# A change to a kernel

A Trainium2 kernel in raw Bass. Each change is traced through the code before it is run; then its result is given, and at the end why.

## The inputs

From the reference program:

~~~python
kernel_name = 'mk_adaln_ffn_d2_seqx_r8_da0e74'
~~~

The reference program's inputs, by name, type and shape:

~~~text
x: float32 [128, 32, 128]
fside_BxS_0: float32 [128, 32]
cond_1024: float32 [128, 128]
L0_ffn_gate_weight: float32 [8, 128]
L0_ffn_gate_bias: float32 [8]
L0_ffn_up_weights: float32 [8, 64, 128]
L0_ffn_down_weights: float32 [8, 128, 64]
L0_ffn_shared_up_weight: float32 [256, 128]
L0_ffn_shared_down_weight: float32 [128, 256]
L1_cond_Wz: float32 [256, 128]
L1_cond_bz: float32 [128]
L1_cond_Wr: float32 [256, 128]
L1_cond_br: float32 [128]
L1_cond_Wh: float32 [256, 128]
L1_cond_bh: float32 [128]
L1_cond_Wp: float32 [128, 128]
L1_cond_bp: float32 [128]
L1_ffn_ln1_w: float32 [128]
L1_ffn_ln1_b: float32 [128]
L1_ffn_w_qkv: float32 [128, 384]
L1_ffn_w_proj: float32 [128, 128]
L1_ffn_ln2_w: float32 [128]
L1_ffn_ln2_b: float32 [128]
L1_ffn_gate_w: float32 [128, 8]
L1_ffn_gate_b: float32 [8]
L1_ffn_w1: float32 [8, 128, 512]
L1_ffn_w2: float32 [8, 512, 128]
~~~

## The kernel

This version passes the check below. Parts that the changes do not touch are left out, as marked.

~~~python
import concourse.bass as bass
from concourse import mybir
from contextlib import ExitStack
F32 = mybir.dt.float32
BF16 = mybir.dt.bfloat16
I32 = mybir.dt.int32
ALU = mybir.AluOpType
ACT = mybir.ActivationFunctionType
AX = mybir.AxisListType
P = 128
B, N, D = 128, 32, 128
T = B * N
G = T // P
BG = P // N
MU, TOL, EPS, ITERS = 0.1, 1e-9, 1e-12, 31
HALF = G // 2
HB = HALF * BG
class Memory:
    def __init__(self, nc, ctx):
        self.nc, self.ctx = nc, ctx
    def sb(self, name, shape, dt=F32):
        return self.ctx.enter_context(self.nc.sbuf_tensor(name, shape, dt))
    def ps(self, name, shape, dt=F32):
        return self.ctx.enter_context(self.nc.psum_tensor(name, shape, dt))
    def sem(self, name):
        return self.ctx.enter_context(self.nc.semaphore(name))
class Chain:
    def __init__(self, eng, sem, start=0):
        self.eng, self.sem, self.n = eng, sem, start
    def step(self, ins):
        ins.then_inc(self.sem, 1)
        self.n = self.n + 1
        self.eng.wait_ge(self.sem, self.n)
def high_halves(t):
    return t[:].bitcast(BF16).rearrange("p k (m two) -> p k m two", two=2)[:, :, :, 1]
def constants(nc, mem, keep):
    ident = keep.sb("ident", [P, P])
# ... lines 38 to 42 left out
    ident_b = keep.sb("ident_b", [P, P], BF16)
    made = mem.sem("const_made")
    with nc.Block() as block:
        @block.gpsimd
        def _(pool):
# ... lines 48 to 57 left out
            for t, width in ((same_batch, N), (own_batch, 1)):
                v = t[:].rearrange("p (b n) -> p b n", n=width)
                c.step(g.memset(t[:], 1.0))
                c.step(g.affine_select(out=v, in_=v, compare_op=ALU.is_ge, fill=0.0, base=0,
                                       pattern=[[-N, BG], [0, width]], channel_multiplier=1))
                c.step(g.affine_select(out=v, in_=v, compare_op=ALU.is_ge, fill=0.0, base=N - 1,
                                       pattern=[[N, BG], [0, width]], channel_multiplier=-1))
    return ident, ident_b, same_batch, own_batch, ones, neg_tol, rounds
def sinkhorn(nc, io, consts, K, KT, u_last, v_last, early, x_n, zeros, sorted_x, cleared):
    ident, ident_b, same_batch, own_batch, ones, neg_tol, rounds = consts
    with ExitStack() as ctx:
        mem = Memory(nc, ctx)
# ... lines 70 to 85 left out
        still = mem.sb("still", [1, 2, ITERS])
# ... lines 87 to 98 left out
        Kv = K[:].rearrange("p (g m) -> p g m", m=D)
        KTv = KT[:].rearrange("p (b n) -> p b n", n=N)
        with nc.Block() as block:
            @block.sync
            def _(sp):
                sp.dma_start(KT[:], io["x_t"]).then_inc(s["xt_in"], 16)
                sp.dma_start(Kv, xv).then_inc(s["x_in"], 16)
                sp.dma_start(c_t[:], io["cond_t"]).then_inc(s["cr_in"], 16)
                sp.dma_start(r_t[:], io["r_t"]).then_inc(s["cr_in"], 16)
                sp.dma_start(early.wx[:], io["gru_wx"].rearrange("(g p) d -> p g d", p=P)).then_inc(early.gru_in, 16)
                sp.dma_start(early.wh[:], io["gru_wh"].rearrange("(g p) d -> p g d", p=P)).then_inc(early.gru_in, 16)
                sp.dma_start(early.wp[:], io["gru_wp"]).then_inc(early.gru_in, 16)
                sp.dma_start(early.bias[:], io["gru_b"]).then_inc(early.gru_in, 16)
                sp.dma_start(early.h_in[:], io["cond_t"]).then_inc(early.gru_in, 16)
# ... lines 113 to 124 stand in the diff
                nc.scalar.activation(KT[:], KT[:], ACT.Exp, scale=-1.0 / MU).then_inc(s["kt_exp"], 1)
                act.wait_ge(s["x_in"], 16)
                nc.scalar.activation(K[:], K[:], ACT.Exp, scale=-1.0 / MU).then_inc(s["k_exp"], 1)
                act.wait_ge(s["k_scaled"], 1)
                nc.scalar.copy(ktp[:, 0, :], KT[:]).then_inc(s["part1"], 1)
                act.wait_ge(s["k_scaled"], 2)
                nc.scalar.copy(kp[:, 0, :], K[:]).then_inc(s["part1"], 1)
            @block.tensor
            def _(pe):
                pe.wait_ge(s["ksum_ready"], 1)
                nc.tensor.matmul(ps_v[0][:, 0:B], ones[:], ktsum[:], start=True, stop=True).then_inc(s["sums_mm"], 1)
                pe.wait_ge(s["ksum_ready"], 2)
                nc.tensor.matmul(ps_v[1][:, 0:G], same_batch[:], ksum[:], start=True, stop=True).then_inc(s["sums_mm"], 1)
# ... lines 138 to 255 left out
        with nc.Block() as block:
            @block.tensor
            def _(pe):
                nc.tensor.matmul(ps_v[0][0:1, 0:ITERS], ones[:, 0:1], moved[:], start=True, stop=True).then_inc(s["overs"], 1)
            @block.vector
            def _(dve):
                v = nc.vector
                c = Chain(dve, s["kdone"])
                dve.wait_ge(s["overs"], 1)
                c.step(v.tensor_scalar(still[:, 0, :], ps_v[0][0:1, 0:ITERS], 0.0, float(2 * ITERS), ALU.is_gt, ALU.mult))
                c.step(v.tensor_tensor(still[:, 1, :], still[:, 0, :], rounds[:], ALU.add))
                c.step(v.tensor_reduce(stop[:], still[:, 1, :], AX.X, ALU.min))
                c.step(v.tensor_scalar(stop_i[:], stop[:], float(ITERS), None, ALU.min))
# ... lines 269 to 283 stand in the diff
        pair_lo = mem.sb("pair_lo", [P, 2 * G, 2])
        best = mem.sb("best", [P, 2 * G])
        second = mem.sb("second", [P, 2 * G])
        third = mem.sb("third", [P, 2 * G])
        gmask = mem.sb("gmask", [P, G, 2])
        eq = mem.sb("eq", [P, G, E])
# ... lines 290 to 509 stand in the diff
                            hidden(p)
                        else:
                            output(p)
                def from_x(t):
                    if t % STEPS == 0:
                        pe.wait_ge(y_read, t // STEPS + 1)
                    if t >= 1:
                        pe.wait_ge(z_done, t)
# ... lines 518 to 531 stand in the diff
                        h = h_in[:]
                    else:
                        pe.wait_ge(y_done, t)
# ... lines 535 to 603 stand in the diff
                            dve.wait_ge(h_done, q)
                        h = h_in[:]
                    else:
                        dve.wait_ge(y_done, t)
                        h = ys[:, t - 1, :]
                    tt(rh[:], gate[:, R, :], h, ALU.mult).then_inc(rh_done, 1)
                    dve.wait_ge(z_done, t + 1)
                    c.step(tt(zh[:], gate[:, Z, :], h, ALU.mult))
                    c.step(tt(kept[:], h, zh[:], ALU.subtract))
# ... lines 613 to 620 stand in the diff
        self.mean = mem.sb(name + "_mean", [P, N])
        self.var = mem.sb(name + "_var", [P, N])
        self.a = mem.sb(name + "_a", [P, N])
        self.root = mem.sb(name + "_root", [P, N])
        self.rstd = mem.sb(name + "_rstd", [P, N])
# ... lines 626 to 633 left out
        c.step(v.scalar_tensor_tensor(out=self.var[:], in0=self.var[:], scalar=1.0 / D, in1=self.a[:],
                                      op0=ALU.mult, op1=ALU.add))
# ... lines 636 to 642 left out
TC = 4
CHUNKS = N // TC
def norm_first(nc, io, consts, ys, y_nat, xn_t):
    ident = consts[0]
    with ExitStack() as ctx:
        mem = Memory(nc, ctx)
# ... lines 649 to 653 left out
        wb_in, y_mm, y_out, stats, own, rooted, xh_done, x_mm, x_out = (
            mem.sem("a_" + n) for n in ("wb_in", "y_mm", "y_out", "stats", "own", "rooted", "xh_done", "x_mm", "x_out"))
        with nc.Block() as block:
            @block.sync
            def _(sp):
                sp.dma_start(wb[:], io["ln1_wb"]).then_inc(wb_in, 16)
            @block.tensor
            def _(pe):
                for c in range(CHUNKS):
                    if c >= 2:
                        pe.wait_ge(y_out, c - 1)
                    for k in range(TC):
                        last = nc.tensor.transpose(ps_n[c % 2][:, k * D:(k + 1) * D], ys[:, c * TC + k, :], ident[:])
# ... lines 667 to 707 left out
def attention(nc, io, consts, xn_t, o_t):
    ident = consts[0]
    CB = 8
    NC = B // CB
    GR = CB // BG
    J, R, DK = 4, 4, 8
# ... lines 714 to 716 left out
        mem = Memory(nc, ctx)
# ... lines 718 to 731 left out
        ps_t = mem.ps("ps_pt", [P, J * P])
# ... lines 733 to 740 left out
            def _(sp):
                sp.dma_start(w_qkv[:].rearrange("p k d -> p (k d)"), io["w_qkv"]).then_inc(w_in, 16)
# ... lines 743 to 834 left out
                def output(c):
                    act.wait_ge(o_mm, c + 1)
                    nc.scalar.copy(o_t[:, :, bass.ds(c * CB, CB)].rearrange("p n b -> p b n"),
                                   ps_o[:, 0:CT].rearrange("p (b n) -> p b n", n=N)).then_inc(o_out, 1)
# ... lines 839 to 899 left out
E_MOE, HID = 8, 4 * D
TILES = T // P + E_MOE - 1
SLOTS = TILES * P
def project_and_route(nc, io, consts, o_t, x2, xh, slot_i, expert_i, ln2_wb):
    ident, ones = consts[0], consts[4]
    E = E_MOE
    with ExitStack() as ctx:
        mem = Memory(nc, ctx)
        st = NormStats(mem, "ln2")
        w_proj = mem.sb("w_proj", [P, D])
        gate_w = mem.sb("gate_w1", [P, E])
        gate_b = mem.sb("gate_b1", [P, E])
        prefer = mem.sb("prefer1", [P, E])
        before = mem.sb("before", [P, P])
# ... lines 914 to 916 left out
        logits = mem.sb("logits1", [P, N, E])
        top = mem.sb("top1", [P, N])
        eq = mem.sb("eq1", [P, N, E])
        hot = mem.sb("hot1", [P, N, E])
        count = mem.sb("count1", [P, E, N])
# ... lines 922 to 928 left out
        ps_p = [mem.ps(f"ps_pr{k}", [P, TC * D]) for k in range(2)]
        ps_x = [mem.ps(f"ps_xt{k}", [P, TC * B]) for k in range(2)]
        ps_l = mem.ps("ps_lg", [P, N, E])
        ps_r = mem.ps("ps_rank", [P, N, E])
        ps_c = mem.ps("ps_count", [P, N, E])
        names = ("w_in", "made", "p_mm", "x2_done", "stats", "own", "rooted", "xh_done", "x_mm", "xn_out", "l_mm",
                 "hot_done", "r_mm")
        w_in, made, p_mm, x2_done, stats, own, rooted, xh_done, x_mm, xn_out, l_mm, hot_done, r_mm = (
            mem.sem("r_" + n) for n in names)
        with nc.Block() as block:
            @block.sync
            def _(sp):
                sp.dma_start(w_proj[:], io["w_proj"]).then_inc(w_in, 16)
                sp.dma_start(gate_w[:], io["gate_w1"]).then_inc(w_in, 16)
                sp.dma_start(gate_b[:], io["gate_b1"].broadcast_to([P, E])).then_inc(w_in, 16)
                sp.dma_start(ln2_wb[:], io["ln2_wb"]).then_inc(w_in, 16)
# ... lines 945 to 987 left out
            def _(act):
                act.wait_ge(stats, 1)
                nc.scalar.activation(st.root[:], st.var[:], ACT.Sqrt).then_inc(rooted, 1)
                act.wait_ge(w_in, 64)
                for c in range(CHUNKS):
                    act.wait_ge(x_mm, c + 1)
                    if c >= 2:
                        act.wait_ge(l_mm, c - 1)
                    nc.scalar.activation(xn[:, c % 2, :], ps_x[c % 2][:], ACT.Identity, scale=ln2_wb[:, 0:1],
                                         bias=ln2_wb[:, 1:2]).then_inc(xn_out, 1)
# ... lines 998 to 1050 left out
def experts(nc, io, consts, x1, x2, xh, slot_i, expert_i, ln2_wb, w1, w2, w_ready, sorted_x, sorted_y, cleared):
    ident = consts[0]
    Q = HID // P
    LEAD = 3
    with ExitStack() as ctx:
        mem = Memory(nc, ctx)
# ... lines 1057 to 1062 left out
        ps_h = [mem.ps(f"m_h{k}", [P, HID]) for k in range(2)]
        ps_t = [mem.ps(f"m_t{k}", [P, HID]) for k in range(2)]
        ps_y = [mem.ps(f"m_y{k}", [P, 512]) for k in range(2)]
# ... lines 1066 to 1070 left out
        with nc.Block() as block:
# ... lines 1072 to 1168 left out
            def _(dve):
# ... lines 1170 to 1185 left out
                for c in range(CHUNKS):
                    here = x2[:, c * TC:(c + 1) * TC, :]
                    dve.wait_ge(r_mm, c + 1)
                    v.tensor_tensor(here, ps_h[c % 2][:].rearrange("p (t d) -> p t d", d=D), here, ALU.add).then_inc(r_out, 1)
                for c in range(CHUNKS):
                    here = x2[:, c * TC:(c + 1) * TC, :]
# ... lines 1192 to 1194 left out
                    v.tensor_tensor(here, here, xh[:, c * TC:(c + 1) * TC, :], ALU.add).then_inc(summed, 1)
        with nc.Block() as block:
            @block.sync
            def _(sp):
                for c in range(CHUNKS):
                    sp.dma_start(io["out"].rearrange("b t d -> b (t d)")[:, c * TC * D:(c + 1) * TC * D],
                                 x2[:, c * TC:(c + 1) * TC, :].rearrange("p t d -> p (t d)")).then_inc(out_done, 16)
                sp.wait_ge(out_done, 16 * CHUNKS)
def adaln_ffn(nc, io):
    with ExitStack() as ctx:
        keep = Memory(nc, ctx)
        buf_a = keep.sb("buf_a", [P, T])
        buf_b = keep.sb("buf_b", [P, T])
# ... lines 1208 to 1214 stand in the diff
        slot_i = keep.sb("slot_i", [P, N], I32)
        expert_i = keep.sb("expert_i", [P, TILES], I32)
        ln2_wb = keep.sb("ln2_wb", [P, 2])
        early = EarlyWeights(keep)
        sorted_x = nc.dram_tensor("sorted_x", (SLOTS, D), F32, kind="Internal").ap()
        sorted_y = nc.dram_tensor("sorted_y", (SLOTS, D), F32, kind="Internal").ap()
# ... lines 1221 to 1227 stand in the diff
        rows = buf_a[:].rearrange("p (t d) -> p t d", d=D)
# ... lines 1229 to 1235 stand in the diff
        experts(nc, io, consts, buf_x1, x2, rows, slot_i, expert_i, ln2_wb, w1, w2, w_ready, sorted_x, sorted_y, cleared)
def kernel(**inputs):
    import numpy as np
    import concourse.bacc as bacc
    from concourse.bass_utils import run_bass_kernel_spmd as run
# ... lines 1241 to 1243 left out
    wz, wr, wh = (a[f"L1_cond_W{k}"] for k in "zrh")
# ... lines 1245 to 1270 left out
    io = {k[3:]: nc.dram_tensor(k, v.shape, F32, kind="ExternalInput").ap() for k, v in laid.items()}
# ... lines 1272 to 1274 left out
~~~

## The check

Each version is built for the chip and then run in the instruction-level simulator with its race detector on. The run must end, and the outputs must be finite and agree with the reference within bounds. A version can fail by a data race, a semaphore race, a deadlock, NaN or inf, wrong values, a read of memory that it has not written, or a refusal by the build. The simulator fills memory that was never written with NaN and refuses most reads of bytes that still belong to an earlier tile.

## Change 1, to the kernel above

~~~diff
--- before.py
+++ after.py
@@ -113,12 +113,16 @@
                 sp.dma_start(early.up[:], io["up0_t"]).then_inc(early.ffn_in, 16)
                 sp.dma_start(early.down[:], io["down0_t"].rearrange("(j p) d -> p j d", p=P)).then_inc(early.ffn_in, 16)
                 sp.dma_start(x_n[:], io["x_nt"]).then_inc(early.ffn_in, 16)
+                sp.dma_start(early.gate_w[:], io["gate_w0_t"]).then_inc(early.gate_in, 16)
+                sp.dma_start(early.gate_b[:], io["gate_b0"].broadcast_to([P, 8])).then_inc(early.gate_in, 16)
                 sp.wait_ge(s["zeroed"], 1)
                 sp.dma_start(sorted_x.rearrange("(j p) d -> p j d", p=P),
                              zeros[:, None, :].broadcast_to([P, TILES, D])).then_inc(cleared, 16)
             @block.gpsimd
             def _(pool):
                 nc.gpsimd.memset(zeros[:], 0.0).then_inc(s["zeroed"], 1)
+                nc.gpsimd.iota(early.prefer[:], pattern=[[-1, 8]], base=8, channel_multiplier=0,
+                               allow_small_or_imprecise_dtypes=True).then_inc(early.pref, 1)
             @block.scalar
             def _(act):
                 act.wait_ge(s["xt_in"], 16)
@@ -269,15 +273,80 @@
                 k = v.value_load(stop_i[0:1, 0:1], min_val=0, max_val=ITERS)
                 c.step(v.tensor_reduce(u_last[:], u_hist[:, k + 1, :].rearrange("p (g b) -> p g b", b=BG), AX.X, ALU.add))
                 c.step(v.tensor_tensor(v_last[:], v_hist[:, k, :], c_t[:], ALU.mult))
-def plan_tokens(nc, io, consts, K, KT, u_last, v_last, cw_t, pt_n):
-    ident, ident_b = consts[0], consts[1]
+class EarlyWeights:
+    def __init__(self, mem):
+        self.wx = mem.sb("gru_wx", [P, 3, D])
+        self.wh = mem.sb("gru_wh", [P, 3, D])
+        self.wp = mem.sb("gru_wp", [P, D])
+        self.bias = mem.sb("gru_b", [P, 4])
+        self.h_in = mem.sb("h_in", [P, B])
+        self.up = mem.sb("up0", [P, 6 * P])
+        self.down = mem.sb("down0", [P, 6, D])
+        self.gate_w = mem.sb("gate_w0", [P, 8])
+        self.gate_b = mem.sb("gate_b0", [P, 8])
+        self.prefer = mem.sb("prefer0", [P, 8])
+        self.gru_in = mem.sem("gru_in")
+        self.ffn_in = mem.sem("ffn_in")
+        self.gate_in = mem.sem("gate_in")
+        self.pref = mem.sem("pref")
+class Schedule:
+    J, JR, STEPS = 6, 4, 4
+    ORDER = (4, 5, 0, 1, 2, 3)
+    QS = N // STEPS
+    PAIRS = QS * J
+    UPS_FIRST = 12
+    DOWNS_FIRST = 8
+    ACT_CAP = 3
+    RELUS = 3
+    def __init__(self):
+        ups = [("up", p) for p in range(self.UPS_FIRST, self.PAIRS)]
+        downs = [("down", p) for p in range(self.DOWNS_FIRST, self.PAIRS)]
+        left = []
+        for k in range(max(len(ups), len(downs))):
+            left += ups[k:k + 1] + downs[k:k + 1]
+        self.slots = [left[3 * t:3 * t + 3] for t in range(N)]
+        self.shared = [self.ORDER[p % self.J] >= self.JR for p in range(self.PAIRS)]
+        self.act_at = [[] for _ in range(N)]
+        self.gate_at = [[] for _ in range(N + 1)]
+        self.add_at = [[] for _ in range(N)]
+        waiting, carried = [], []
+        for t in range(N):
+            fresh = carried
+            carried = []
+            for k, (what, p) in enumerate(self.slots[t]):
+                if what == "up":
+                    (fresh if k == 0 else carried).append(p)
+                elif p % self.J == self.J - 1:
+                    self.add_at[t].append(p // self.J)
+            waiting += [("relu", p) for p in fresh] + [("square", p) for p in fresh if not self.shared[p]]
+            self.act_at[t], waiting = waiting[:self.ACT_CAP], waiting[self.ACT_CAP:]
+            self.gate_at[t if t >= N - 2 * self.STEPS else t + 1] += [p for what, p in self.act_at[t] if what == ("relu" if self.shared[p] else "square")]
+        assert not waiting and not carried
+        lead = list(range(self.UPS_FIRST))
+        late = [p for p in lead if not self.shared[p]]
+        self.relus = self.count([lead] + [[p for what, p in ops if what == "relu"] for ops in self.act_at])
+        self.squares = self.count([lead] + [[p for what, p in ops if what == "square"] for ops in self.act_at])
+        self.late = late[self.JR:self.JR + 2]
+        self.late_at = [late[self.JR + 2 + k:self.JR + 3 + k] for k in range(N)]
+        self.gates = self.count([late[:self.JR + 2]] + [x + y for x, y in zip(self.late_at, self.gate_at)])
+    def count(self, groups):
+        order = [p for group in groups for p in group]
+        return {p: k + 1 for k, p in enumerate(order)}
+def plan_ffn_gru(nc, io, consts, K, KT, u_last, v_last, pt_n, x_n, x1, ys, early, w1, w2, w_ready):
+    ident = consts[0]
     E, GE = 8, 4
     CH = 4
+    W = 512
+    CB = CH * BG
+    Z, R, C = range(3)
+    S = Schedule()
+    J, JR, STEPS, QS, PAIRS, ORDER = S.J, S.JR, S.STEPS, S.QS, S.PAIRS, S.ORDER
+    SLOTS_H = S.UPS_FIRST + 2
+    wx, wh, wp, bias, h_in, up, down = early.wx, early.wh, early.wp, early.bias, early.h_in, early.up, early.down
+    gate_w, gate_b, prefer = early.gate_w, early.gate_b, early.prefer
+    cw_d = nc.dram_tensor("cw_d", (E, T), F32, kind="Internal").ap()
     with ExitStack() as ctx:
         mem = Memory(nc, ctx)
-        gate_w = mem.sb("gate_w", [P, E])
-        gate_b = mem.sb("gate_b", [P, E])
-        prefer = mem.sb("prefer", [P, E])
         scores = mem.sb("scores", [P, G, E])
         biased = mem.sb("biased", [P, G, E])
         pair_hi = mem.sb("pair_hi", [P, 2 * G, 2])
@@ -290,220 +359,91 @@
         top = mem.sb("top", [P, G])
         hot = mem.sb("hot", [P, 2, G, E])
         cw = mem.sb("cw", [P, G, E])
-        cw_left = mem.sb("cw_left", [P, G, E])
-        cw_parts = mem.sb("cw_parts", [P, G, E, 3], BF16)
-        ps_t = [mem.ps(f"ps_t{h}", [P, 512]) for h in range(2)]
-        ps_l = mem.ps("ps_l", [P, G, E])
-        ps_c = [mem.ps(f"ps_c{h}", [3 * E, 1024], BF16) for h in range(2)]
-        gate_in, pref, scaled, t_mm, pt_ready, turned, l_mm, scored, dve_s, split, c_mm, c_copied = (
-            mem.sem(n) for n in ("gate_in", "pref", "scaled", "t_mm", "pt_ready", "pt_turned", "l_mm", "scored", "rt_dve", "split",
-                                 "c_mm", "c_copied"))
-        with nc.Block() as block:
-            @block.sync
-            def _(sp):
-                sp.dma_start(gate_w[:], io["gate_w0_t"]).then_inc(gate_in, 16)
-                sp.dma_start(gate_b[:], io["gate_b0"].broadcast_to([P, E])).then_inc(gate_in, 16)
-            @block.gpsimd
-            def _(pool):
-                nc.gpsimd.iota(prefer[:], pattern=[[-1, E]], base=E, channel_multiplier=0,
-                               allow_small_or_imprecise_dtypes=True).then_inc(pref, 1)
-            @block.tensor
-            def _(pe):
-                pe.wait_ge(gate_in, 32)
-                for c in range(G // CH):
-                    pe.wait_ge(scaled, c + 1)
-                    if c >= 2:
-                        pe.wait_ge(pt_ready, c - 1)
-                    for g in range(CH):
-                        gg = c * CH + g
-                        last = nc.tensor.transpose(ps_t[c % 2][:, g * P:(g + 1) * P], K[:, gg * P:(gg + 1) * P], ident[:])
-                    last.then_inc(t_mm, 1)
-                for c in range(G // CH):
-                    pe.wait_ge(pt_ready, c + 1)
-                    for gg in range(c * CH, (c + 1) * CH):
-                        last = nc.tensor.matmul(ps_l[:, gg, :], KT[:, gg * P:(gg + 1) * P], gate_w[:], start=True, stop=True)
-                last.then_inc(l_mm, 1)
-                pe.wait_ge(split, 1)
-                for c in range(G // 8):
-                    if c >= 2:
-                        pe.wait_ge(c_copied, c - 1)
-                    for g in range(8):
-                        last = nc.tensor.transpose(ps_c[c % 2][:, g * P:(g + 1) * P],
-                                                   cw_parts[:, c * 8 + g].rearrange("p e k -> p (e k)"), ident_b[:])
-                    last.then_inc(c_mm, 1)
-            @block.scalar
-            def _(act):
-                by_token = pt_n[:].rearrange("p (n b) -> p n b", b=B)
-                for c in range(G // CH):
-                    act.wait_ge(pt_ready, c + 1)
-                    nc.scalar.copy(by_token[:, :, c * CH * BG:(c + 1) * CH * BG].rearrange("p n b -> p b n"),
-                                   KT[:, c * CH * P:(c + 1) * CH * P].rearrange("p (b n) -> p b n", n=N)).then_inc(turned, 1)
-                act.wait_ge(l_mm, 1)
-                nc.scalar.activation(scores[:], ps_l[:], ACT.Sigmoid).then_inc(scored, 1)
-                cw_by_token = cw_t[:].rearrange("e (n b) -> e n b", b=B)
-                for c in range(G // 8):
-                    act.wait_ge(c_mm, c + 1)
-                    nc.scalar.copy(cw_by_token[:, :, c * 8 * BG:(c + 1) * 8 * BG].rearrange("e n b -> e b n"),
-                                   ps_c[c % 2][:].rearrange("e (b n) -> e b n", n=N)).then_inc(c_copied, 1)
-            @block.vector
-            def _(dve):
-                v = nc.vector
-                Kv = K[:].rearrange("p (g m) -> p g m", m=D)
-                W = CH * P
-                NB = CH * BG
-                for c in range(G // CH + 1):
-                    if c < G // CH:
-                        v.tensor_tensor(Kv[:, c * CH:(c + 1) * CH, :], Kv[:, c * CH:(c + 1) * CH, :],
-                                        u_last[:, c * CH:(c + 1) * CH, None].broadcast_to([P, CH, D]),
-                                        ALU.mult).then_inc(scaled, 1)
-                    if c >= 1:
-                        b = c - 1
-                        dve.wait_ge(t_mm, b + 1)
-                        v.tensor_tensor(KT[:, b * W:(b + 1) * W].rearrange("p (b n) -> p b n", n=N),
-                                        ps_t[b % 2][:].rearrange("p (b n) -> p b n", n=N),
-                                        v_last[:, b * NB:(b + 1) * NB, None].broadcast_to([P, NB, N]),
-                                        ALU.mult).then_inc(pt_ready, 1)
-                c = Chain(dve, dve_s)
-                dve.wait_ge(scored, 1)
-                dve.wait_ge(pref, 1)
-                dve.wait_ge(gate_in, 32)
-                c.step(v.tensor_tensor(biased[:], scores[:], gate_b[:, None, :].broadcast_to([P, G, E]), ALU.add))
-                quad = biased[:].rearrange("p g (q h w) -> p (g q) h w", q=2, w=2)
-                c.step(v.tensor_tensor(pair_hi[:], quad[:, :, :, 0], quad[:, :, :, 1], ALU.max))
-                c.step(v.tensor_tensor(pair_lo[:], quad[:, :, :, 0], quad[:, :, :, 1], ALU.min))
-                c.step(v.tensor_tensor(best[:], pair_hi[:, :, 0], pair_hi[:, :, 1], ALU.max))
-                c.step(v.tensor_tensor(second[:], pair_hi[:, :, 0], pair_hi[:, :, 1], ALU.min))
-                c.step(v.tensor_tensor(third[:], pair_lo[:, :, 0], pair_lo[:, :, 1], ALU.max))
-                c.step(v.tensor_tensor(second[:], second[:], third[:], ALU.max))
-                c.step(v.tensor_tensor(best[:], best[:], second[:], ALU.add))
-                gs = best[:].rearrange("p (g q) -> p g q", q=2)
-                c.step(v.tensor_tensor(gmask[:, :, 0], gs[:, :, 0], gs[:, :, 1], ALU.is_ge))
-                c.step(v.tensor_tensor(gmask[:, :, 1], gs[:, :, 0], gs[:, :, 1], ALU.is_lt))
-                c.step(v.tensor_tensor(biased[:].rearrange("p g (q w) -> p (g q) w", q=2),
-                                       biased[:].rearrange("p g (q w) -> p (g q) w", q=2),
-                                       gmask[:].rearrange("p g q -> p (g q)")[:, :, None].broadcast_to([P, 2 * G, GE]), ALU.mult))
-                for n in range(2):
-                    c.step(v.tensor_reduce(top[:], biased[:], AX.X, ALU.max))
-                    c.step(v.tensor_tensor(eq[:], biased[:], top[:, :, None].broadcast_to([P, G, E]), ALU.is_equal))
-                    c.step(v.tensor_tensor(eq[:], eq[:], prefer[:, None, :].broadcast_to([P, G, E]), ALU.mult))
-                    c.step(v.tensor_reduce(top[:], eq[:], AX.X, ALU.max))
-                    c.step(v.tensor_tensor(hot[:, n], eq[:], top[:, :, None].broadcast_to([P, G, E]), ALU.is_equal))
-                    if n == 0:
-                        c.step(v.scalar_tensor_tensor(out=biased[:], in0=hot[:, 0], scalar=-1e30, in1=biased[:],
-                                                      op0=ALU.mult, op1=ALU.add))
-                c.step(v.tensor_tensor(hot[:, 0], hot[:, 0], hot[:, 1], ALU.add))
-                c.step(v.tensor_tensor(cw[:], hot[:, 0], scores[:], ALU.mult))
-                c.step(v.tensor_reduce(top[:], cw[:], AX.X, ALU.add))
-                c.step(v.tensor_scalar(top[:], top[:], 1e-20, None, ALU.add))
-                c.step(v.reciprocal(top[:], top[:]))
-                c.step(v.tensor_tensor(cw[:], cw[:], top[:, :, None].broadcast_to([P, G, E]), ALU.mult))
-                c.step(v.tensor_scalar(cw[:], cw[:], 2.5, None, ALU.mult))
-                c.step(v.tensor_copy(cw_parts[:, :, :, 0], cw[:]))
-                c.step(v.tensor_tensor(cw_left[:], cw[:], cw_parts[:, :, :, 0], ALU.subtract))
-                c.step(v.tensor_copy(cw_parts[:, :, :, 1], cw_left[:]))
-                v.tensor_tensor(cw_parts[:, :, :, 2], cw_left[:], cw_parts[:, :, :, 1], ALU.subtract).then_inc(split, 1)
-class EarlyWeights:
-    def __init__(self, mem):
-        self.wx = mem.sb("gru_wx", [P, 3, D])
-        self.wh = mem.sb("gru_wh", [P, 3, D])
-        self.wp = mem.sb("gru_wp", [P, D])
-        self.bias = mem.sb("gru_b", [P, 4])
-        self.h_in = mem.sb("h_in", [P, B])
-        self.up = mem.sb("up0", [P, 6 * P])
-        self.down = mem.sb("down0", [P, 6, D])
-        self.gru_in = mem.sem("gru_in")
-        self.ffn_in = mem.sem("ffn_in")
-def ffn_and_gru(nc, io, pt_n, x_n, cw_t, x1, ys, early, w1, w2, w_ready):
-    J, JR, W = 6, 4, 512
-    STEPS = 4
-    QS = N // STEPS
-    PAIRS = QS * J
-    AHEAD = J + 2
-    LAG = 2
-    Z, R, C = range(3)
-    wx, wh, wp, bias, h_in, up, down = early.wx, early.wh, early.wp, early.bias, early.h_in, early.up, early.down
-    with ExitStack() as ctx:
-        mem = Memory(nc, ctx)
-        spread = mem.sb("spread", [24, JR, 2, 64], BF16)
-        relu = mem.sb("relu", [P, 3, W])
-        rc = mem.sb("rc", [P, 2, W])
-        gated = mem.sb("gated", [P, 3, W])
+        relu = mem.sb("relu", [P, S.RELUS, W])
+        act2 = mem.sb("act2", [P, SLOTS_H, W])
+        cw_b = mem.sb("cw_b", [P, 2, JR, W])
         gate = mem.sb("gate", [P, 3, B])
         rh = mem.sb("rh", [P, B])
         zh = mem.sb("zh", [P, B])
         kept = mem.sb("kept", [P, B])
         fresh = mem.sb("fresh", [P, B])
-        ps_h = [mem.ps(f"ps_h{h}", [P, W]) for h in range(2)]
-        ps_cw = mem.ps("ps_cw", [P, W])
-        ps_y = mem.ps("ps_y", [P, W])
+        ps_h = [mem.ps(f"ps_h{k}", [P, W]) for k in range(2)]
+        ps_y = [mem.ps(f"ps_y{k}", [P, W]) for k in range(2)]
         ps_r = mem.ps("ps_gr", [P, 512])
         ps_z = mem.ps("ps_gz", [P, 512])
         ps_c = [mem.ps(f"ps_gc{k}", [P, 512]) for k in range(2)]
         ps_p = ps_c[1]
-        made, h_mm, cw_mm, y_mm, h_read, cw_read, g_ready, y_read = (
-            mem.sem("f_" + n) for n in ("made", "h_mm", "cw_mm", "y_mm", "h_read", "cw_read", "g_ready", "y_read"))
+        ps_t = ps_c
+        ps_l = ps_r[:, 0:G * E].rearrange("p (g e) -> p g e", e=E)
+        ps_w = (ps_z, ps_c[0], ps_c[1])
+        cw_t = K[0:E, :]
+        cw_nb = cw_t.rearrange("e (n b) -> e n b", b=B)
+        pt_nb = pt_n[:].rearrange("p (n b) -> p n b", b=B)
+        scaled, t_mm, pt_ready, turned, l_mm, scored, dve_s, weighed, w_mm, w_even, w_odd, w_out, w_back0, w_back1 = (
+            mem.sem("p_" + n) for n in ("scaled", "t_mm", "pt_ready", "turned", "l_mm", "scored", "dve", "weighed", "w_mm",
+                                        "w_even", "w_odd", "w_out", "w_back0", "w_back1"))
+        w_back = (w_back0, w_back1)
+        h_mm, y_mm, relu_done, squared, gated, y_read = (
+            mem.sem("f_" + n) for n in ("h_mm", "y_mm", "relu_done", "squared", "gated", "y_read"))
         gates_mm, c_mm, p_mm, r_done, z_done, c_done, h_done, rh_done, y_done, own = (
             mem.sem("g_" + n) for n in ("gates_mm", "c_mm", "p_mm", "r_done", "z_done", "c_done", "h_done", "rh_done",
                                         "y_done", "own"))
-        def in_step(t):
-            first = (t // STEPS) * J + AHEAD
-            slots = []
-            for n in range(3 * (t % STEPS), 3 * (t % STEPS) + 3):
-                p = first + n // 2
-                if n % 2 == 0:
-                    slots.append(("up", p + LAG))
-                else:
-                    slots.append(("down", p))
-            real = [x if x[1] < PAIRS else None for x in slots]
-            return [x for x in real[:1] if x], [x for x in real[1:] if x]
-        lead = [("up", p) for p in range(LAG)]
-        for p in range(AHEAD):
-            lead += [("up", p + LAG), ("down", p)]
         with nc.Block() as block:
             @block.sync
             def _(sp):
-                sp.dma_start(w1[:], io["w1"]).then_inc(w_ready, 16)
-                sp.dma_start(w2[:], io["w2"]).then_inc(w_ready, 16)
-            @block.gpsimd
-            def _(pool):
-                g = nc.gpsimd
-                c = Chain(pool, made)
-                c.step(g.memset(spread[:], 1.0))
-                c.step(g.affine_select(out=spread[:], in_=spread[:], compare_op=ALU.is_ge, fill=0.0, base=0,
-                                       pattern=[[-6, JR], [-3, 2], [0, 64]], channel_multiplier=1))
-                c.step(g.affine_select(out=spread[:], in_=spread[:], compare_op=ALU.is_ge, fill=0.0, base=2,
-                                       pattern=[[6, JR], [3, 2], [0, 64]], channel_multiplier=-1))
-                for p in range(PAIRS):
-                    q, j = divmod(p, J)
-                    pool.wait_ge(h_read, p + 1)
-                    if p >= 3:
-                        pool.wait_ge(y_mm, p - 2)
-                    other = relu[:, p % 3, :]
-                    if j < JR:
-                        pool.wait_ge(cw_read, q * JR + j + 1)
-                        other = rc[:, j % 2, :]
-                    g.tensor_tensor(gated[:, p % 3, :], relu[:, p % 3, :], other, ALU.mult).then_inc(g_ready, 1)
+                sp.wait_ge(w_even, G // CH // 2)
+                sp.wait_ge(w_odd, G // CH // 2)
+                sp.dma_start(cw_d[:, 0:2 * W], cw_t[:, 0:2 * W]).then_inc(w_out, 16)
+                sp.dma_start(cw_d[:, 2 * W:T], cw_t[:, 2 * W:T]).then_inc(w_out, 16)
+                for q in range(QS):
+                    tok = slice(q * W, (q + 1) * W)
+                    sp.wait_ge(w_out, 32)
+                    if q >= 2:
+                        sp.wait_ge(gated, S.gates[(q - 1) * J - 1])
+                    for half in range(2):
+                        sp.dma_start(cw_b[half * 64:half * 64 + 64, q % 2],
+                                     cw_d[:, tok].rearrange("(j h) w -> h j w", h=2)[half][None].broadcast_to([64, JR, W])
+                                     ).then_inc(w_back[q % 2], 16)
+                    if q == 1:
+                        sp.dma_start(w1[:], io["w1"]).then_inc(w_ready, 16)
+                        sp.dma_start(w2[:], io["w2"]).then_inc(w_ready, 16)
             @block.tensor
             def _(pe):
                 mm = nc.tensor.matmul
+                def turn_plan(c):
+                    pe.wait_ge(scaled, c + 1)
+                    if c >= 2:
+                        pe.wait_ge(pt_ready, c - 1)
+                    for gg in range(c * CH, (c + 1) * CH):
+                        last = nc.tensor.transpose(ps_t[c % 2][:, (gg - c * CH) * P:(gg - c * CH + 1) * P],
+                                                   K[:, gg * P:(gg + 1) * P], ident[:])
+                    last.then_inc(t_mm, 1)
+                def logits(c):
+                    pe.wait_ge(pt_ready, c + 1)
+                    for gg in range(c * CH, (c + 1) * CH):
+                        last = mm(ps_l[:, gg, :], KT[:, gg * P:(gg + 1) * P], gate_w[:], start=True, stop=True)
+                    last.then_inc(l_mm, 1)
+                def turn_weights(c):
+                    if c >= 3:
+                        pe.wait_ge(w_odd if c % 2 == 0 else w_even, (c - 3) // 2 + 1)
+                    for g in range(CH):
+                        last = nc.tensor.transpose(ps_w[c % 3][0:E, g * P:(g + 1) * P], cw[:, c * CH + g, :], ident[:])
+                    last.then_inc(w_mm, 1)
                 def hidden(p):
-                    q, j = divmod(p, J)
-                    tok = slice(q * W, (q + 1) * W)
+                    q, k = divmod(p, J)
+                    j = ORDER[k]
                     if p >= 2:
-                        pe.wait_ge(h_read, p - 1)
-                    mm(ps_h[p % 2][:], up[:, j * P:(j + 1) * P], pt_n[:, tok], start=True, stop=True).then_inc(h_mm, 1)
-                    if j < JR:
-                        r = q * JR + j
-                        if r >= 1:
-                            pe.wait_ge(cw_read, r)
-                        mm(ps_cw[:], spread[:, j].rearrange("p a b -> p (a b)"), cw_t[:, tok],
-                           start=True, stop=True).then_inc(cw_mm, 1)
+                        pe.wait_ge(relu_done, S.relus[p - 2])
+                    mm(ps_h[p % 2][:], up[:, j * P:(j + 1) * P], pt_n[:, q * W:(q + 1) * W], start=True, stop=True).then_inc(h_mm, 1)
                 def output(p):
-                    q, j = divmod(p, J)
-                    if j == 0 and q >= 1:
-                        pe.wait_ge(y_read, q)
-                    pe.wait_ge(g_ready, p + 1)
-                    mm(ps_y[:], down[:, j, :], gated[:, p % 3, :], start=j == 0, stop=j == J - 1).then_inc(y_mm, 1)
+                    q, k = divmod(p, J)
+                    if k == 0 and q >= 2:
+                        pe.wait_ge(y_read, q - 1)
+                    if p < S.UPS_FIRST and S.shared[p]:
+                        pe.wait_ge(squared, S.squares[p])
+                    else:
+                        pe.wait_ge(gated, S.gates[p])
+                    mm(ps_y[q % 2][:], down[:, ORDER[k], :], act2[:, p % SLOTS_H, :], start=k == 0, stop=k == J - 1).then_inc(y_mm, 1)
                 def ffn(slots):
                     for what, p in slots:
                         if what == "up":
@@ -518,14 +458,29 @@
                     mm(ps_r[:, 0:B], wx[:, R, :], x1[:, t, :], start=True, stop=False)
                     mm(ps_z[:, 0:B], wx[:, Z, :], x1[:, t, :], start=True, stop=False)
                     mm(ps_c[t % 2][:, 0:B], wx[:, C, :], x1[:, t, :], start=True, stop=False)
+                pe.wait_ge(early.gate_in, 32)
+                for c in range(G // CH):
+                    turn_plan(c)
+                    if c >= 1:
+                        logits(c - 1)
+                logits(G // CH - 1)
                 pe.wait_ge(early.ffn_in, 48)
-                pe.wait_ge(made, 3)
-                ffn(lead)
+                pe.wait_ge(turned, G // CH)
+                for p in range(S.UPS_FIRST):
+                    hidden(p)
+                for p in (0, 1):
+                    output(p)
+                pe.wait_ge(weighed, 1)
+                pe.wait_ge(scored, 1)
+                for c in range(G // CH):
+                    turn_weights(c)
+                for p in range(2, S.DOWNS_FIRST):
+                    output(p)
                 pe.wait_ge(early.gru_in, 80)
                 from_x(0)
                 for t in range(N):
                     q, k = divmod(t, STEPS)
-                    before, after = in_step(t)
+                    slots = S.slots[t]
                     if k == 0:
                         if q >= 1:
                             pe.wait_ge(h_done, q)
@@ -535,69 +490,150 @@
                         h = ys[:, t - 1, :]
                     mm(ps_r[:, 0:B], wh[:, R, :], h, start=False, stop=True).then_inc(gates_mm, 1)
                     mm(ps_z[:, 0:B], wh[:, Z, :], h, start=False, stop=True).then_inc(gates_mm, 1)
-                    ffn(before)
+                    ffn(slots[:1])
                     pe.wait_ge(rh_done, t + 1)
                     mm(ps_c[t % 2][:, 0:B], wh[:, C, :], rh[:], start=False, stop=True).then_inc(c_mm, 1)
                     if t + 1 < N:
                         from_x(t + 1)
-                    if k < STEPS - 1:
-                        ffn(after)
-                    else:
-                        ffn(after[:1])
-                        if q < QS - 1:
-                            pe.wait_ge(y_done, t + 1)
-                            mm(ps_p[:, 0:B], wp[:], ys[:, t, :], start=True, stop=True).then_inc(p_mm, 1)
-                        ffn(after[1:])
+                    ffn(slots[1:2])
+                    if k == STEPS - 1 and q < QS - 1:
+                        pe.wait_ge(y_done, t + 1)
+                        mm(ps_p[:, 0:B], wp[:], ys[:, t, :], start=True, stop=True).then_inc(p_mm, 1)
+                    ffn(slots[2:])
             @block.scalar
             def _(act):
                 fn = nc.scalar.activation
-                def ffn(slots):
-                    for what, p in slots:
-                        if what == "up":
-                            act.wait_ge(h_mm, p + 1)
-                            if p >= 3:
-                                act.wait_ge(g_ready, p - 2)
-                            fn(relu[:, p % 3, :], ps_h[p % 2][:], ACT.Relu).then_inc(h_read, 1)
-                ffn(lead)
+                def rectify(p):
+                    act.wait_ge(h_mm, p + 1)
+                    if p >= S.RELUS:
+                        before = p - S.RELUS
+                        if before in S.squares:
+                            act.wait_ge(squared, S.squares[before])
+                        else:
+                            act.wait_ge(gated, S.gates[before])
+                    fn(relu[:, p % S.RELUS, :], ps_h[p % 2][:], ACT.Relu).then_inc(relu_done, 1)
+                def square(p):
+                    act.wait_ge(relu_done, S.relus[p])
+                    if p >= SLOTS_H:
+                        act.wait_ge(y_mm, p - SLOTS_H + 1)
+                    fn(act2[:, p % SLOTS_H, :], relu[:, p % S.RELUS, :], ACT.Square).then_inc(squared, 1)
+                def ffn(ops):
+                    for what, p in ops:
+                        if what == "relu":
+                            rectify(p)
+                        else:
+                            square(p)
+                for c in range(G // CH):
+                    act.wait_ge(pt_ready, c + 1)
+                    nc.scalar.copy(pt_nb[:, :, c * CB:(c + 1) * CB].rearrange("p n b -> p b n"),
+                                   KT[:, c * CH * P:(c + 1) * CH * P].rearrange("p (b n) -> p b n", n=N)).then_inc(turned, 1)
+                act.wait_ge(l_mm, G // CH)
+                fn(scores[:], ps_l, ACT.Sigmoid).then_inc(scored, 1)
+                for p in range(S.UPS_FIRST):
+                    rectify(p)
+                    square(p)
+                for c in range(0, G // CH, 2):
+                    act.wait_ge(w_mm, c + 1)
+                    nc.scalar.copy(cw_nb[:, :, c * CB:(c + 1) * CB],
+                                   ps_w[c % 3][0:E, :].rearrange("e (b n) -> e n b", n=N)).then_inc(w_even, 1)
                 act.wait_ge(early.gru_in, 80)
                 for t in range(N):
                     q, k = divmod(t, STEPS)
-                    before, after = in_step(t)
                     act.wait_ge(gates_mm, t * 2 + 1)
                     fn(gate[:, R, :], ps_r[:, 0:B], ACT.Sigmoid, bias=bias[:, R:R + 1]).then_inc(r_done, 1)
                     act.wait_ge(gates_mm, t * 2 + 2)
                     fn(gate[:, Z, :], ps_z[:, 0:B], ACT.Sigmoid, bias=bias[:, Z:Z + 1]).then_inc(z_done, 1)
-                    ffn(before)
                     act.wait_ge(c_mm, t + 1)
                     fn(gate[:, C, :], ps_c[t % 2][:, 0:B], ACT.Tanh, bias=bias[:, C:C + 1]).then_inc(c_done, 1)
-                    ffn(after)
+                    ops = S.act_at[t]
                     if k == STEPS - 1 and q < QS - 1:
+                        ffn(ops[:1])
                         act.wait_ge(p_mm, q + 1)
                         fn(h_in[:], ps_p[:, 0:B], ACT.Tanh, bias=bias[:, 3:4]).then_inc(h_done, 1)
+                        ffn(ops[1:])
+                    else:
+                        ffn(ops)
             @block.vector
             def _(dve):
-                tt = nc.vector.tensor_tensor
-                def ffn(slots):
-                    for what, p in slots:
-                        q, j = divmod(p, J)
-                        if what == "up" and j < JR:
-                            r = q * JR + j
-                            dve.wait_ge(h_read, p + 1)
-                            dve.wait_ge(cw_mm, r + 1)
-                            if p >= 2:
-                                dve.wait_ge(g_ready, p - 1)
-                            tt(rc[:, j % 2, :], relu[:, p % 3, :], ps_cw[:], ALU.mult).then_inc(cw_read, 1)
-                        if what == "down" and j == J - 1:
-                            dve.wait_ge(y_mm, p + 1)
-                            tt(x1[:, q * STEPS:(q + 1) * STEPS, :].rearrange("p n b -> p (n b)"), ps_y[:],
-                               x_n[:, q * W:(q + 1) * W], ALU.add).then_inc(y_read, 1)
+                v = nc.vector
+                tt = v.tensor_tensor
+                def gating(p):
+                    q, k = divmod(p, J)
+                    here = act2[:, p % SLOTS_H, :]
+                    if S.shared[p]:
+                        dve.wait_ge(relu_done, S.relus[p])
+                        if p >= SLOTS_H:
+                            dve.wait_ge(y_mm, p - SLOTS_H + 1)
+                        r = relu[:, p % S.RELUS, :]
+                        tt(here, r, r, ALU.mult).then_inc(gated, 1)
+                    else:
+                        dve.wait_ge(squared, S.squares[p])
+                        dve.wait_ge(w_back[q % 2], 32 * (q // 2) + 32)
+                        tt(here, here, cw_b[:, q % 2, ORDER[k], :], ALU.mult).then_inc(gated, 1)
+                def add(q):
+                    dve.wait_ge(y_mm, (q + 1) * J)
+                    tt(x1[:, q * STEPS:(q + 1) * STEPS, :].rearrange("p n b -> p (n b)"), ps_y[q % 2][:],
+                       x_n[:, q * W:(q + 1) * W], ALU.add).then_inc(y_read, 1)
+                Kv = K[:].rearrange("p (g m) -> p g m", m=D)
+                for c in range(G // CH + 1):
+                    if c < G // CH:
+                        tt(Kv[:, c * CH:(c + 1) * CH, :], Kv[:, c * CH:(c + 1) * CH, :],
+                           u_last[:, c * CH:(c + 1) * CH, None].broadcast_to([P, CH, D]), ALU.mult).then_inc(scaled, 1)
+                    if c >= 1:
+                        b = c - 1
+                        dve.wait_ge(t_mm, b + 1)
+                        tt(KT[:, b * W:(b + 1) * W].rearrange("p (b n) -> p b n", n=N),
+                           ps_t[b % 2][:].rearrange("p (b n) -> p b n", n=N),
+                           v_last[:, b * CB:(b + 1) * CB, None].broadcast_to([P, CB, N]), ALU.mult).then_inc(pt_ready, 1)
+                c = Chain(dve, dve_s)
+                dve.wait_ge(early.pref, 1)
+                dve.wait_ge(early.gate_in, 32)
+                dve.wait_ge(scored, 1)
+                c.step(tt(biased[:], scores[:], gate_b[:, None, :].broadcast_to([P, G, E]), ALU.add))
+                quad = biased[:].rearrange("p g (q h w) -> p (g q) h w", q=2, w=2)
+                c.step(tt(pair_hi[:], quad[:, :, :, 0], quad[:, :, :, 1], ALU.max))
+                c.step(tt(pair_lo[:], quad[:, :, :, 0], quad[:, :, :, 1], ALU.min))
+                c.step(tt(best[:], pair_hi[:, :, 0], pair_hi[:, :, 1], ALU.max))
+                c.step(tt(second[:], pair_hi[:, :, 0], pair_hi[:, :, 1], ALU.min))
+                c.step(tt(third[:], pair_lo[:, :, 0], pair_lo[:, :, 1], ALU.max))
+                c.step(tt(second[:], second[:], third[:], ALU.max))
+                c.step(tt(best[:], best[:], second[:], ALU.add))
+                gs = best[:].rearrange("p (g q) -> p g q", q=2)
+                c.step(tt(gmask[:, :, 0], gs[:, :, 0], gs[:, :, 1], ALU.is_ge))
+                c.step(tt(gmask[:, :, 1], gs[:, :, 0], gs[:, :, 1], ALU.is_lt))
+                c.step(tt(biased[:].rearrange("p g (q w) -> p (g q) w", q=2),
+                          biased[:].rearrange("p g (q w) -> p (g q) w", q=2),
+                          gmask[:].rearrange("p g q -> p (g q)")[:, :, None].broadcast_to([P, 2 * G, GE]), ALU.mult))
+                for n in range(2):
+                    c.step(v.tensor_reduce(top[:], biased[:], AX.X, ALU.max))
+                    c.step(tt(eq[:], biased[:], top[:, :, None].broadcast_to([P, G, E]), ALU.is_equal))
+                    c.step(tt(eq[:], eq[:], prefer[:, None, :].broadcast_to([P, G, E]), ALU.mult))
+                    c.step(v.tensor_reduce(top[:], eq[:], AX.X, ALU.max))
+                    c.step(tt(hot[:, n], eq[:], top[:, :, None].broadcast_to([P, G, E]), ALU.is_equal))
+                    if n == 0:
+                        c.step(v.scalar_tensor_tensor(out=biased[:], in0=hot[:, 0], scalar=-1e30, in1=biased[:],
+                                                      op0=ALU.mult, op1=ALU.add))
+                c.step(tt(hot[:, 0], hot[:, 0], hot[:, 1], ALU.add))
+                c.step(tt(cw[:], hot[:, 0], scores[:], ALU.mult))
+                c.step(v.tensor_reduce(top[:], cw[:], AX.X, ALU.add))
+                c.step(v.tensor_scalar(top[:], top[:], 1e-20, None, ALU.add))
+                c.step(v.reciprocal(top[:], top[:]))
+                v.scalar_tensor_tensor(out=cw[:], in0=cw[:], scalar=2.5, in1=top[:, :, None].broadcast_to([P, G, E]),
+                                       op0=ALU.mult, op1=ALU.mult).then_inc(weighed, 1)
+                for b in range(1, G // CH, 2):
+                    dve.wait_ge(w_mm, b + 1)
+                    v.tensor_copy(cw_nb[:, :, b * CB:(b + 1) * CB],
+                                  ps_w[b % 3][0:E, :].rearrange("e (b n) -> e n b", n=N)).then_inc(w_odd, 1)
                 dve.wait_ge(early.ffn_in, 48)
-                ffn(lead)
+                for p in range(2, J):
+                    gating(p)
+                add(0)
+                for p in S.late:
+                    gating(p)
                 dve.wait_ge(early.gru_in, 80)
                 c = Chain(dve, own)
                 for t in range(N):
                     q, k = divmod(t, STEPS)
-                    before, after = in_step(t)
                     dve.wait_ge(r_done, t + 1)
                     if k == 0:
                         if q >= 1:
@@ -613,8 +649,10 @@
                     dve.wait_ge(c_done, t + 1)
                     c.step(tt(fresh[:], gate[:, Z, :], gate[:, C, :], ALU.mult))
                     tt(ys[:, t, :], kept[:], fresh[:], ALU.add).then_inc(y_done, 1)
-                    ffn(before)
-                    ffn(after)
+                    for p in S.late_at[t] + S.gate_at[t]:
+                        gating(p)
+                    for n in S.add_at[t]:
+                        add(n)
 class NormStats:
     def __init__(self, mem, name):
         self.six = mem.sb(name + "_six", [P, N, 6])
@@ -1208,7 +1246,6 @@
         buf_x1 = keep.sb("x1", [P, N, B])
         buf_c = keep.sb("buf_c", [P, T])
         buf_d = keep.sb("buf_d", [P, T])
-        cw_t = keep.sb("cw_t", [24, T], BF16)
         u_last = keep.sb("u_last", [P, G])
         v_last = keep.sb("v_last", [P, B])
         zeros = keep.sb("zeros", [P, D])
@@ -1221,7 +1258,6 @@
         cleared, w_ready = keep.sem("cleared"), keep.sem("w_ready")
         consts = constants(nc, keep, keep)
         sinkhorn(nc, io, consts, buf_a, buf_b, u_last, v_last, early, buf_d, zeros, sorted_x, cleared)
-        plan_tokens(nc, io, consts, buf_a, buf_b, u_last, v_last, cw_t, buf_c)
         w1 = keep.sb("w1", [P, E_MOE * HID])
         w2 = keep.sb("w2", [P, E_MOE * HID])
         ys = buf_a[:].rearrange("p (t b) -> p t b", b=B)
@@ -1229,7 +1265,7 @@
         x2 = buf_b[:].rearrange("p (t d) -> p t d", d=D)
         xn_t = buf_c[:].rearrange("p (b n) -> p b n", n=N)
         o_t = buf_d[:].rearrange("p (n b) -> p n b", b=B)
-        ffn_and_gru(nc, io, buf_c, buf_d, cw_t, buf_x1, ys, early, w1, w2, w_ready)
+        plan_ffn_gru(nc, io, consts, buf_a, buf_b, u_last, v_last, buf_c, buf_d, buf_x1, ys, early, w1, w2, w_ready)
         norm_first(nc, io, consts, ys, x2, xn_t)
         attention(nc, io, consts, xn_t, o_t)
         project_and_route(nc, io, consts, o_t, x2, rows, slot_i, expert_i, ln2_wb)
~~~

### Trace

1. Diff in order.
 - Sinkhorn's block gains two DMAs (`early.gate_w`, `early.gate_b`, sem `gate_in`) and the iota into `early.prefer` (sem `pref`).
 - `EarlyWeights` moves up and gains those tiles and semaphores.
 - `Schedule` is new.
 - `plan_tokens` and `ffn_and_gru` merge into `plan_ffn_gru`. `cw_t` becomes `K[0:E, :]`, written to DRAM `cw_d` and read back into `cw_b` (`w_even`, `w_odd`, `w_out`, `w_back0/1`). `act2` has 14 slots, `relu` 3. `ps_y` is doubled and `ps_r/ps_z/ps_c` are reused for logits and transposes.
 - The GRU loop takes its FFN work from `S`.
 - The caller drops `cw_t` and one call.

2. Early loads. PE and DVE wait `early.gate_in` 32 (two DMAs of 16), so both have landed. DVE waits `early.pref` 1 before using `prefer`. GpSimd writes SBUF only. The new tiles belong to `keep`, so leaving sinkhorn does not free them.

3. Space. PSUM: `ps_h` 2, `ps_y` 2, `ps_r`, `ps_z`, `ps_c` 2 make 8 banks, exactly the eight the Trainium skill's PSUM page gives. SBUF per partition: five 16 KiB buffers 80, `w1`+`w2` 32, `act2` 28, `cw_b` 16, `relu` 6, routing tiles about 8, early weights about 10, GRU tiles 3.5, constants and others about 5. That is near 190 KiB against roughly 208.

4. Bank reuse. Is a bank overwritten while read? `ps_t = ps_c`: `turn_plan(c)` waits `pt_ready` c-1, and `logits(7)` waits `pt_ready` 8 before any weight transpose. `ps_l` lies in `ps_r`; PE waits `scored` before `from_x(0)`. `turn_weights(c)` cycles three banks: c=3 waits `w_even` 1 (chunk 0), c=4 `w_odd` 1 (chunk 1), c=5 `w_even` 2 (chunk 2), c=7 `w_odd` 2... the formula gives (7-3)//2+1=3, and chunk 4 is even, so the semaphore needs care.

5. Step 4's last case corrected: c=7 is odd, so `w_odd if c % 2 == 0 else w_even` picks `w_even` 3, which is chunk 4. c=6 picks `w_odd` 2, chunk 3. `from_x(0)` then writes `ps_z` and `ps_c[0]`, last read by copies 6 and 7. It waits `y_read` 1, from `add(0)`, which follows `gating(2)` with `dve.wait_ge(w_back[q % 2], 32)`. The read-back follows SP's waits for `w_even` 4 and `w_odd` 4. Closed.

6. `cw_t` in `K`, and `ys` in the same buffer. The copies into K[0:8] wait `w_mm`, after all transposes of K and thus after the scaling. Columns are disjoint: chunk c takes 16 b values per n. Could `ys[:, 0]` overwrite weights still being sent out? Read-backs wait `w_out` 32, the full sum of two DMAs, as the DMA page of the Trainium skill requires, and DVE has passed `w_back[0]` 32 before the time loop. Only DVE writes `ys`. That question closes.

7. Values and layout. `cw_d` row e=2j+h goes to partitions 64h..64h+63, slot j, matching the removed `spread` (-6 per j, -3 per half). Columns are n-major as in `pt_n`; q covers 512 tokens, 4 steps. Non-shared pairs give relu squared times weight and shared pairs relu squared, as before. `ORDER` indexes `up`, `down` and `cw_b` alike, and `start=k == 0` starts each q on its own bank.

8. `cw_b` reuse. q=2 waits `gates[5]`=4 (pairs 2,3,4,5). q=3 waits `gates[11]`: order 2,3,4,5,8,9,10,11 gives 8. q=4 waits `gates[17]`, after 18 in `gate_at[5]`, and 14, 15, 16 come earlier. The two DMAs of one q give 32; the next pair on that parity is issued only after readers passed, so `32 * (q // 2) + 32` cannot be met by a mixture.

9. Schedule by hand. Items: t=0 up12, down8, up13; t=1 down9, up14, down10; t=2 up15, down11, up16; t=3 down12, up17, down13. ACT: t=0 relu12; t=1 relu13; t=2 relu14, relu15, square14; t=3 square15, relu16, square16; t=4 relu17, relu18, square17; t=5 relu19. Gates: 12 at 1, 13 at 2, 14 at 3, 15 and 16 at 4, then 18, 17 at 5, 19 at 6. It repeats every four steps.

10. Deadlock? A slot-0 down needs its gate by t-1, the others by t. Down12 at t=3 slot 0: gate 1. Down15 at t=5 slot 0: gate 4. Down17 at t=6: gate 5. Down18 at t=7 slot 0: gate 5. Lead pairs: 8 and 9 before the loop, 10 at 0, 11 at 1, ahead of their downs. Ups: up16 at t=2 slot 2 needs relu14, first op after that step's tanh; up18 at t=4 slot 0 needs relu16 at t=3, after `p_mm`, itself issued after slot 1. `add(1)` is at t=2 and generally 4q-2, before `from_x(4q)` at 4q-1.

11. Tail. up47 is at t=23 slot 1, carried; relu47 and square47 fall at t=24, gated at t=24. Down44 at t=24 slot 0 has gate 23; down45, down46 slots 1, 2 have gate 24; down47 at t=25 slot 0 has gate 24; `add(7)` at 25. `waiting` and `carried` end empty, so the assert holds.

12. relu15 waits `gated` for 12 and relu16 for 13, the DVE readers, and likewise three pairs after each later shared pair; others wait `squared`. `act2` slot p%14: square(14) and later writes wait `y_mm` p-13, and outputs run in p order. Lead shared pairs 0, 1, 6, 7 wait `squared`, and none of them is in `gates`. The counts follow the execution order, also where `ops[:1]` and `ops[1:]` split. `output(12)` waits `y_read` 1 before restarting `ps_y[0]`.

13. GRU banks. `ps_p` is `ps_c[1]`: at t=3 PE waits `y_done` 4, implying the tanh read. `from_x(5)` reuses it after the `h_done` 1 wait at t=4. `from_x(4)` writes the other bank. Lead order: PE's `turn_weights(3)` needs ACT's first even copy, which follows twelve rectify/square pairs whose matmuls were already issued, so the start-up has no cycle.

14. Weighing. The riskiest new access is the GRU output overwriting `K` while the weights leave by DMA; `sp.wait_ge(w_out, 32)` ahead of the read-back, with the `w_back` wait in `gating`, orders it. The strided interleaved writes of K by two engines are disjoint in bytes. No fault was found; the forecast is that it passes.

Verdict before the run: it passes the check (chance of passing: 87 in 100).

### Result

The version passed the check. It also gave the right result on a Trainium2 chip.

## Why change 1 passed

A near version deadlocked:

~~~text
DeadlockException: Deadlock detected!
simulate(): machine quiescent with 54 timeline(s) still parked — deadlock:
  core 0 I-1282: parked on SemWait { wait: SyncWait { sync_type: semaphore, id: 151, ant_name: Some("f_gated"), wait_mode: sem_ge_imm, wait_value: Some(44), wait_reg: None }, receive_overhead_ns: 29 }
  core 0 I-1775: parked on SemWait { wait: SyncWait { sync_type: semaphore, id: 154, ant_name: Some("g_c_mm"), wait_mode: sem_ge_imm, wait_value: Some(26), wait_reg: None }, receive_overhead_ns: 8 }
[cut]
~~~

From that version to this one:

~~~diff
--- before.py
+++ after.py
@@ -321,5 +321,5 @@
             waiting += [("relu", p) for p in fresh] + [("square", p) for p in fresh if not self.shared[p]]
             self.act_at[t], waiting = waiting[:self.ACT_CAP], waiting[self.ACT_CAP:]
-            self.gate_at[t + 1] = [p for what, p in self.act_at[t] if what == ("relu" if self.shared[p] else "square")]
+            self.gate_at[t if t >= N - 2 * self.STEPS else t + 1] += [p for what, p in self.act_at[t] if what == ("relu" if self.shared[p] else "square")]
         assert not waiting and not carried
         lead = list(range(self.UPS_FIRST))
~~~

The easiest place to break is the tail of the GRU loop. `UPS_FIRST` is 12 and `DOWNS_FIRST` is 8, so the ups run out at t=23. Downs 44, 45 and 46 fill t=24, and down 47 becomes slot 0 of t=25. PE runs `ffn(slots[:1])` before the `c_mm` matmul of that step, while DVE gates only after `dve.wait_ge(c_done, t + 1)`. The rule, from the code, is that a slot-0 down needs its gate in an earlier step.

ACT squares 47 at t=24. The near version puts its gate at `t + 1`, which is 25. There are 44 gates (48 pairs less the shared lead pairs 0, 1, 6, 7), so `output(47)` waits `gated` 44. PE waits for DVE, DVE for ACT's `c_done` 26, and ACT for `c_mm` 26, which PE issues later.

The message shows both ends: `f_gated` 44, which only `output(47)` asks for, and `g_c_mm` 26, which only ACT waits on. I-1282 and I-1775 are likely those PE and ACT waits.

`t if t >= N - 2 * self.STEPS else t + 1` puts gate 47 at t=24, and `+=` keeps gates 45 and 46 already listed there.

The trace in hindsight. The forecast was right. Steps 10 and 11 decided it. Step 10 gives the rule for slot-0 downs, and step 11 finds "down47 at t=25 slot 0 has gate 24", exactly the pair on which the near version stopped. The recount agrees: up47 at t=23 slot 1, relu47 and square47 at t=24, 44 gates in all.

Step 4's unfinished c=7 case, "`w_odd` 2", is corrected by step 5: `w_even` 3, chunk 4.

Step 14 names the overwrite of `K` as the riskiest access; the near run shows the gate placement as the fragile place. The pass settles the doubts on bank reuse, `cw_b` reuse and space for the checker, and the chip gave the right result too.

To carry over. When in-order engines follow a precomputed software pipeline, recount the tail where one work stream runs out: each consumer placed before a step's critical matmul needs its producer ahead of any wait on that matmul, direct or through another engine; where the producer stands behind that wait in its step, as the gates do here, it must come in an earlier step.
